# A change to a kernel

A Trainium2 kernel in raw Bass. Each change is traced through the code before it is run; then its result is given, and at the end why.

## The inputs

From the reference program:

~~~python
kernel_name = 'mk_macaron_d2_jaxref_r8_3a67de'
~~~

The reference program's inputs, by name, type and shape:

~~~text
L0_attn_x: float32 [2, 1024, 128]
L0_attn_W_kqv: float32 [384, 128]
L0_attn_W_proj: float32 [128, 128]
L0_attn_q_norm_w: float32 [8]
L0_attn_k_norm_w: float32 [8]
L0_ffn_w_qr: float32 [4, 128]
L0_ffn_w_kvr: float32 [4, 128]
L0_ffn_w_q: float32 [4, 512, 128]
L0_ffn_w_kv: float32 [4, 1024, 128]
L0_ffn_w_out: float32 [4, 128, 512]
L0_ffn_null_kv: float32 [2, 4, 8, 1, 64]
L0_ffn_null_token: float32 [1, 1, 128]
L1_attn_Wq: float32 [128, 128]
L1_attn_Wk: float32 [128, 128]
L1_attn_Wv: float32 [128, 128]
L1_attn_Wp: float32 [128, 128]
L1_attn_bp: float32 [128]
L1_attn_conv_w: float32 [128, 3]
L1_attn_conv_b: float32 [128]
L1_ffn_ln_w: float32 [128]
L1_ffn_Wg: float32 [128, 8]
L1_ffn_bg: float32 [8]
L1_ffn_W1a: float32 [8, 128, 512]
L1_ffn_b1a: float32 [8, 512]
L1_ffn_W1b: float32 [8, 128, 512]
L1_ffn_b1b: float32 [8, 512]
L1_ffn_W2: float32 [8, 512, 128]
L1_ffn_b2: float32 [8, 128]
~~~

## The kernel

This version passes the check below. Parts that the changes do not touch are left out, as marked.

~~~python
from contextlib import ExitStack
import concourse.bass as bass
from concourse import mybir
P, LOG_P = 128, 7
B, T, D = 2, 1024, 128
NT = B * T // P
TB = T // P
HALF = 512
SEG = T // 4
spot = lambda t: (t % 2, 32 * (t % (T // P) // 2) + 16 * (t // (T // P)))
NC = B * T // HALF
G, NQ, NK, FH, FDH = 4, 128, 64, 8, 64
# ... lines 13 to 30 left out
E_, F_ = 8, 512
# ... lines 32 to 38 left out
LOWEST = -3.0e38
C_ID, C_IOTA, C_ROW1, C_SPARE, C_K, C_ISQ, C_ISK, C_I8 = 0, 128, 256, 257, 258, 259, 260, 261
C_MASK, C_COS, C_SIN = 272, 400, 464
C_UPPER, C_N = 528, 656
AW_KQV, AW_PROJ, AW_NW, AW_NWT, AW_N = 0, 384, 512, 528, 530
# ... lines 44 to 52 stand in the diff
    for n in range(NNARROW):
        order.append((HT * NWIDE + n, 1))
        for _ in range(RUNS[n] if n < len(RUNS) else 0):
            order.append((HT * wide, HT))
            wide += 1
    return order
TILES = _tiles()
NTILE = len(TILES)
COLS, PICKS = HT * NWIDE + NNARROW, 2 * NT
# ... lines 62 to 64 left out
RC_NARROW = RC_WIDE + NTILE
RC_HALF = RC_NARROW + NTILE
RC_COL = RC_HALF + NTILE
RC_SPARE = RC_COL + COLS
RC_TOK = RC_SPARE + COLS
RC_MTOK = RC_TOK + PICKS
RC_N = RC_MTOK + PICKS
# ... lines 72 to 77 stand in the diff
by_act = lambda t: t % 2 == 1
KEYS_DVE = (4, 9, 14)
KEYS_ACT = [t for t in range(NT) if t not in KEYS_DVE]
SIGNALS = {
    "ffn": dict(logits=3, L=1, scaled=2, pos=2, posT=2, S=NT, gather=B, XG=B, sigp=2, expsig=2,
                proj=2 * G, T=G, V=G, st_out=16 * 4, st_in=16, ST=4, score=G * B, shifted=G * B, expd=G * B, rsum=G * B,
                prob=G * B - 1, last_prob=1, PTp=G * B, PT=G * B, outp=G * B, o_high=G * B, o_rest=G * B, O=2 * G * B, scat=NT, shares=1, nulls=2, nullk=B,
# ... lines 85 to 91 stand in the diff
    with ctx:
        sems = {}
        kinds = ["ffn", "attn", "ffn", "moe", "lin", "moe"][start:n_sub]
        last = len(kinds) - 1
        def sem(name, i=None):
            if i is not None and name not in _EVERY and name not in _ROOTS and name != "offset":
                name = f"{kinds[i]}_{name}"
            if name not in sems:
                sems[name] = ctx.enter_context(nc.semaphore(name))
            return sems[name]
        def at(name, i, n):
            if name in _EVERY:
                return sem(name), n + i * _EVERY[name]
            if name in _ROOTS:
                return sem(name), n + sum(B if kind in ("attn", "lin") else 1 for kind in kinds[:i])
            if name == "offset":
                return sem(name), n + sum(dict(attn=0, lin=B).get(kind, 1) for kind in kinds[:i])
            before = kinds[:i].count(kinds[i])
            return sem(name, i), n + (before * SIGNALS[kinds[i]][name] if before else 0)
        def x_of(i, c):
            return (sem("x_chunk"), NC * (i - 1) + c + 1) if i else (sem(f"chunk_in{c}"), 16)
        def landed(n, slots):
            return 16 * sum(TILES[m % NTILE][1] for m in range(n % slots, n + 1, slots))
        def sb(name, shape, dt=F32):
            return ctx.enter_context(nc.sbuf_tensor(name, shape, dt))
        X = sb("X", [P, NT, D])
# ... lines 118 to 126 left out
        stats = sb("stats", [P, NT, 6])
# ... lines 128 to 145 left out
        ps = ctx.enter_context(nc.psum_tensor("ps", [P, 8, HALF], F32))
        def carve(sizes, space=None):
            at, views = 0, {}
            carve.at = {}
            space = arena[:, :] if space is None else space
# ... lines 151 to 158 left out
        ident = consts[:, C_ID:C_ID + P]
# ... lines 160 to 166 left out
        S = rounded("S", carve.at["S"], [P, B, TB, SLOTS])
# ... lines 168 to 183 left out
        L, LW, GT, EQ, CE = (v[k] for k in ("L", "LW", "GT", "EQ", "CE"))
# ... lines 185 to 189 left out
        before, whole = L[:, SEG:SEG + P], L[:, SEG + P:SEG + 2 * P]
        whole32 = LW[:, SEG:SEG + 32]
        spread = GT[:, SEG:2 * SEG].rearrange("p (u r) -> p u r", r=32)
        L, LW, GT, EQ, CE = (x[:, 0:SEG] for x in (L, LW, GT, EQ, CE))
# ... lines 194 to 237 left out
        units, nwide, nodd, cwide, codd, cnarrow, step, over_ = (v["expert"][:, E_ * n:E_ * (n + 1)] for n in range(8))
# ... lines 239 to 257 left out
        yf = v["yf"].rearrange("p (t k d) -> p t k d", t=NT, k=2)
# ... lines 259 to 274 left out
        assert sorted((qc, kt) for qc, kts in ORDER for kt in kts) == [(qc, kt) for qc in range(QC) for kt in range(4 * qc + 4)]
# ... lines 276 to 304 left out
        def _(sp):
            for t in range(4):
                sp.dma_start(X[:, 4 * t:4 * t + 4, :], a["x"][:, 4 * t:4 * t + 4, :]).then_inc(sem(f"chunk_in{t}"), 16)
# ... lines 308 to 325 left out
            def attn(i):
                if i:
                    sp.wait_ge(*x_of(i, NC - 1))
                for b in range(B):
                    ts = slice(T * b, T * (b + 1))
# ... lines 331 to 339 left out
                    for hg in range(NHG):
# ... lines 341 to 343 left out
                        for k, dst in enumerate((Qs, Ks)):
                            src = scr[k].rearrange("(h r d) m t -> (r d m) h t", r=2, d=AD)
                            sp.dma_start(dst[:, pair, ts], src[:, pair, ts]).then_inc(sem(stacked(b, hg), i), 16)
                sp.wait_ge(sem("once"), 3)
                unbounded = sp.value_load(flag[0:1, 0:1], min_val=0, max_val=1)
                with sp.If(unbounded > 0):
                    for b in range(B):
                        ts = slice(T * b, T * (b + 1))
                        sp.wait_ge(*at("mx", i, 2 * b + 2))
                        for c in range(3):
                            sp.dma_start(scr_m[c, :, ts], msp[0:AH, c, :]).then_inc(sem("scrm", i), 16)
# ... lines 355 to 359 left out
            def moe(i):
                before = kinds[:i].count("moe")
                if i:
                    sp.wait_ge(*x_of(i, NC - 1))
# ... lines 364 to 371 left out
                for j in range(NTILE):
                    slot = (before * NTILE + j) % WSLOT
                    if j == EARLY:
                        sp.wait_ge(sem(f"xt_in{before * NTILE % XSLOT}"), landed(before * NTILE, XSLOT))
# ... lines 376 to 382 left out
                for c in range(NC):
                    sp.dma_start(yf[:, 4 * c:4 * c + 4].rearrange("p t k d -> p t (k d)"),
                                 yd[HALF * 2 * c:HALF * 2 * (c + 1), :].rearrange("(t p k) d -> p t (k d)", p=P, k=2)
                                 ).then_inc(sem(f"chunk_in{c}"), 16)
# ... lines 387 to 401 left out
            for c in range(NC):
                sp.wait_ge(*x_of(last + 1, c))
                sp.dma_start(out[:, 4 * c:4 * c + 4, :], X[:, 4 * c:4 * c + 4, :]).then_inc(sem("stored"), 16)
            sp.wait_ge(sem("stored"), 16 * NC)
        @block.gpsimd
        def _(pool):
            nc.gpsimd.memset(warm[:, :], 1.0).then_inc(sem("warm"), 1)
            pool.wait_ge(sem("const_in"), 32)
            nc.gpsimd.tensor_scalar(centre, ident, -1.0 / D, None, ALU.add).then_inc(sem("warm"), 1)
            def ffn(i):
                if i == 0:
                    nc.gpsimd.memset(nullvo[:, :, :], 0.0).then_inc(sem("warm"), 1)
                else:
                    pool.wait_ge(*x_of(i, NC - 1))
                for c in range(NC):
                    pool.wait_ge(*at("xn_high", i, 2 * c + 2))
                    ts = slice(4 * c, 4 * c + 4)
# ... lines 419 to 426 left out
                for n, t in enumerate(KEYS_ACT):
# ... lines 428 to 430 left out
                    nc.gpsimd.tensor_tensor(KD[:, n % 8], iota1[:, 0:NK].unsqueeze(1).broadcast_to([P, G, NK]),
                                            posT[:, j, r + G:r + 2 * G].unsqueeze(2).broadcast_to([P, G, NK]),
                                            ALU.subtract).then_inc(sem("kdiff", i), 1)
# ... lines 434 to 439 left out
                nc.gpsimd.tensor_tensor(X[:, :, :], X[:, :, :], Xn[:, :, :], ALU.add).then_inc(sem("nulls", i), 1)
# ... lines 441 to 468 left out
            def lin(i):
                if i:
                    pool.wait_ge(*x_of(i, NC - 1))
# ... lines 472 to 478 left out
            def attn(i):
                if i:
                    pool.wait_ge(*x_of(i, NC - 1))
# ... lines 482 to 496 left out
            def moe(i):
                before = kinds[:i].count("moe")
                def gather(j):
                    slot = (before * NTILE + j) % XSLOT
# ... lines 501 to 509 left out
                nc.gpsimd.tensor_scalar(tsel[:, 0, :], route[:, RC_HALF:RC_HALF + NTILE], over_[:, 0:1], None, ALU.is_ge)
                tiles_of = route[:, RC_WIDE:RC_WIDE + 2 * NTILE].rearrange("p (k j) -> p k j", k=2)
                nc.gpsimd.tensor_tensor(big, tiles_of.unsqueeze(1).broadcast_to([P, E_, 2, NTILE]),
                                        ends_.broadcast_to([P, E_, 2, NTILE]), ALU.subtract).then_inc(sem("passed", i), 1)
# ... lines 514 to 519 left out
                nc.gpsimd.tensor_tensor(tsel[:, 1, :], big[:, 0, 1, :], big[:, 0, 0, :], ALU.subtract).then_inc(sem("passed", i), 1)
# ... lines 521 to 525 left out
                nc.gpsimd.tensor_scalar(tab, big[:, 0, 0, :], float(E_ - 1), 0.0, ALU.min, ALU.add).then_inc(sem("table", i), 1)
# ... lines 527 to 530 left out
                for j in range(NTILE):
                    if j + XSLOT - 1 < NTILE:
                        gather(j + XSLOT - 1)
                    if j == 0:
                        pool.wait_ge(*at("index", i, 2))
                    slot = (before * NTILE + j) % YSLOT
                    pool.wait_ge(*at("y", i, j + 1))
                    col, width = TILES[j]
                    for h in range(width):
# ... lines 540 to 550 stand in the diff
        def _(dve):
            chain = dict(dve_chain=0, maxima_chain=0)
            def link(ins, name="dve_chain"):
                chain[name] += 1
                ins.then_inc(sem(name), 1)
                dve.wait_ge(sem(name), chain[name])
            def row_stats(c, i):
                for t in range(4 * c, 4 * c + 4):
                    ins = nc.vector.bn_stats(stats[:, t, :], X[:, t, :])
                link(ins)
                for t in range(4 * c, 4 * c + 4):
                    ins = nc.vector.bn_aggr(mv[:, t, :], stats[:, t, :])
                link(ins)
                if kinds[i] in ("attn", "lin"):
                    if c == 1:
                        variance(i, 0)
                    if c == 2:
                        inverse_root(i, 0)
                        if kinds[i] == "lin":
                            offsets(i, 0)
                            scaled_rows(i, 0)
                    if c == 3:
                        variance(i, 1)
                        if kinds[i] == "lin":
                            inverse_root(i, 1)
                            offsets(i, 1)
                            scaled_rows(i, 1)
                elif c == NC - 1:
                    variance(i, None)
                    inverse_root(i, None)
                    if kinds[i] == "ffn":
                        spread_roots(i)
                    offsets(i, None)
            def tiles(b):
                return range(NT) if b is None else range(TB * b, TB * (b + 1))
            def of_batch(b):
                ts = slice(tiles(b)[0], tiles(b)[-1] + 1)
                return [mv[:, ts, 1]] + [rt[:, k, ts] for k in range(4)]
            def variance(i, b):
                v, var, root, r, w = of_batch(b)
                if kinds[i] == "moe":
# ... lines 592 to 605 left out
                nc.vector.tensor_copy(spread.rearrange("p u (b r) -> p u b r", b=B),
                                      rt[:, 2, :].rearrange("p (b u) -> p u b", b=B).unsqueeze(3).broadcast_to([P, TB, B, 16])
                                      ).then_inc(sem("scaled", i), 1)
            def offsets(i, b):
                ts = slice(tiles(b)[0], tiles(b)[-1] + 1)
                nc.vector.scalar_tensor_tensor(out=rt[:, 3, ts], in0=mv[:, ts, 0], scalar=-1.0, in1=rt[:, 2, ts],
                                               op0=ALU.mult, op1=ALU.mult).then_inc(sem("offset", i), 1)
            def scaled_rows(i, b):
                for t in tiles(b):
                    if not by_act(t):
                        nc.vector.tensor_scalar(Xn[:, t, :], X[:, t, :], mv[:, t, 0:1], rt[:, 2, t:t + 1],
                                                ALU.subtract, ALU.mult).then_inc(sem("xn", i), 1)
            def score_bound():
                dve.wait_ge(sem("smallw_in"), 48)
                link(nc.vector.tensor_tensor(bound[:, 0:AD], attw[:, AW_NW:AW_NW + AD],
                                             attw[:, AW_NW + AD:AW_NW + 2 * AD], ALU.mult))
                link(nc.vector.tensor_reduce(bound[:, AD:AD + 1], bound[:, 0:AD], AX.X, ALU.max,
# ... lines 623 to 628 left out
            def ffn(i):
                if i == 0:
                    dve.wait_ge(sem("const_in"), 32)
                link(nc.vector.tensor_reduce(whole32, ident.rearrange("p (s r) -> p r s", r=32), AX.X, ALU.add))
                four = whole32.unsqueeze(1).broadcast_to([P, 4, 32])
                nc.vector.tensor_copy(whole.rearrange("p (s r) -> p s r", r=32), four)
                nc.vector.tensor_tensor(before.rearrange("p (s r) -> p s r", r=32),
# ... lines 636 to 661 left out
                nc.vector.tensor_reduce(sm[:, 0:1], GT[:, 0:NQ], AX.X, ALU.min)
                link(nc.vector.tensor_reduce(sm[:, 1:2], GT[:, NQ:NQ + NK], AX.X, ALU.min))
# ... lines 664 to 671 left out
                link(nc.vector.tensor_tensor(sm[:, 12:13], consts[:, C_K:C_K + 1], sm[:, 8:9], ALU.subtract))
# ... lines 673 to 697 left out
                        ).then_inc(sem("S", i), 1)
# ... lines 699 to 785 left out
                for c in range(NC):
                    dve.wait_ge(*at("scat", i, 4 * (c + 1)))
                    for j in range(4):
                        summed = ps[:, j, 0:D] if c == 0 else ps[:, (6, 4, 6)[c - 1] + j // 2, 256 * (j % 2):256 * (j % 2) + D]
                        ins = nc.vector.scalar_tensor_tensor(out=X[:, 4 * c + j, :], in0=summed,
                                                             scalar=shares[:, 1, 4 * c + j:4 * c + j + 1],
                                                             in1=X[:, 4 * c + j, :], op0=ALU.mult, op1=ALU.add)
                    ins.then_inc(sem("x_chunk"), 1)
                    dve.wait_ge(*x_of(i + 1, c))
                    if i < last:
                        row_stats(c, i + 1)
            def moe(i):
                before = kinds[:i].count("moe")
# ... lines 799 to 809 left out
                for k in range(2):
                    link(nc.vector.tensor_reduce(top[:, k, :], lg, AX.X, ALU.max))
                    link(nc.vector.tensor_tensor(eq_, lg, wide(top[:, k, :]), ALU.is_equal))
                    link(nc.vector.tensor_tensor(eq_, eq_, backwards, ALU.mult))
                    link(nc.vector.tensor_reduce(rev, eq_, AX.X, ALU.max))
# ... lines 815 to 819 left out
                nc.vector.tensor_tensor(gw[:, 0, :], top[:, 1, :], top[:, 0, :], ALU.subtract).then_inc(sem("pick", i), 1)
# ... lines 821 to 830 left out
                nc.vector.tensor_reduce(nwide, full[:, :, 1::HT], AX.X, ALU.add)
                link(nc.vector.tensor_reduce(units, full, AX.X, ALU.add))
                link(nc.vector.scalar_tensor_tensor(out=nodd, in0=nwide, scalar=-float(HT), in1=units, op0=ALU.mult, op1=ALU.add))
                nc.vector.tensor_tensor_scan(cwide, nwide, nwide, 0.0, ALU.add, ALU.max)
                link(nc.vector.tensor_tensor_scan(codd, nodd, nodd, 0.0, ALU.add, ALU.max))
                link(nc.vector.tensor_scalar(over_, cwide[:, E_ - 1:E_].broadcast_to([P, E_]), -float(NWIDE), 0.0, ALU.add, ALU.max))
# ... lines 837 to 848 stand in the diff
                link(nc.vector.tensor_tensor(re_, re_, lg, ALU.add))
                link(nc.vector.tensor_tensor(q_, oh, re_.unsqueeze(1).broadcast_to([P, 2, NT, E_]), ALU.mult))
                link(nc.vector.tensor_reduce(qv, q_.rearrange("p k t e -> p (k t) e"), AX.X, ALU.add))
                link(nc.vector.tensor_copy(place, qv))
                link(nc.vector.tensor_scalar(col, place, LOG_P, None, ALU.arith_shift_right))
                nc.vector.scalar_tensor_tensor(out=low, in0=col, scalar=-float(P), in1=qv, op0=ALU.mult, op1=ALU.add
# ... lines 855 to 859 left out
                for n in range(PICKS):
# ... lines 861 to 863 left out
                    if n % (PICKS // 4) == PICKS // 4 - 1:
                        ins.then_inc(sem("rows", i), 1)
# ... lines 866 to 876 left out
                def hidden(j):
                    slot, rows = (before * NTILE + j) % WSLOT, P * TILES[j][1]
                    for f in range(FT):
                        k = FT * j + f
                        dve.wait_ge(*at("silu", i, k + 1))
                        nc.vector.scalar_tensor_tensor(out=hT[:, j % 2, f, 0:rows], in0=ps[:, 3 + k % 3, 0:rows],
                                                       scalar=raw[:, slot, EW_BB + f:EW_BB + f + 1], in1=sl[:, k % 3, 0:rows],
                                                       op0=ALU.add, op1=ALU.mult).then_inc(sem("h", i), 1)
                def rows_out(j):
                    n = before * NTILE + j
# ... lines 887 to 894 left out
                    dve.wait_ge(*at("down", i, j + 1))
# ... lines 896 to 898 left out
                    nc.vector.tensor_tensor(y, ps[:, 7 if j == NTILE - 1 else 6, 0:P * width].rearrange("p (h d) -> p h d", h=width),
                                            raw[:, wslot, EW_B2:EW_B2 + D].unsqueeze(1).broadcast_to([P, width, D]), ALU.add
                                            ).then_inc(sem("sum", i), 1)
                    dve.wait_ge(*at("sum", i, j + 1))
                    nc.vector.tensor_tensor(y, y, wt[:, 2, 0:width].unsqueeze(2).broadcast_to([P, width, D]),
                                            ALU.mult).then_inc(sem("y", i), 1)
                for j in range(NTILE + 1):
                    if j < NTILE:
                        hidden(j)
# ... lines 908 to 916 stand in the diff
            def lin(i):
                def local(b):
                    ts = slice(T * b, T * (b + 1))
                    dve.wait_ge(*at("xT", i, 2 * b + 2))
                    link(nc.vector.tensor_scalar(loc[:, ts], XT[:, ts], linc[:, LC_CW + 1:LC_CW + 2], linc[:, LC_CB:LC_CB + 1],
# ... lines 922 to 940 left out
                for c in range(NC):
                    dve.wait_ge(*at("qexp", i, c + 1))
                    sl_ = slice(HALF * c, HALF * (c + 1))
# ... lines 944 to 964 left out
                for c in range(NC):
                    dve.wait_ge(*at("lproj", i, c + 1))
                    xs = X[:, 4 * c:4 * c + 4, :]
                    nc.vector.tensor_tensor(xs, xs, ps[:, c, :].rearrange("p (t d) -> p t d", t=4), ALU.add
                                            ).then_inc(sem("x_chunk"), 1)
                    dve.wait_ge(*x_of(i + 1, c))
                    if i < last:
                        row_stats(c, i + 1)
            def attn(i):
                dve.wait_ge(sem("smallw_in"), 48)
                def square_sums(t):
                    dve.wait_ge(*at("sq", i, t + 1))
                    nc.vector.tensor_reduce(ss[:, t, :], sq[:, t % 2, :].rearrange("p (h d) -> p h d", d=AD),
                                            AX.X, ALU.add).then_inc(sem("ss", i), 1)
# ... lines 979 to 1008 left out
                def rest_of(n):
                    parts, ts, k = parts_of(n)
# ... lines 1011 to 1014 left out
                    nc.vector.scalar_tensor_tensor(out=rest[:, n % 2, :], in0=ps[:, n % 4, :],
                                                   scalar=attw[:, AW_NWT + k:AW_NWT + k + 1], in1=parts[:, 0, ts],
                                                   op0=ALU.mult, op1=ALU.subtract).then_inc(sem("rest", i), 1)
                def third_part(n):
                    parts, ts, k = parts_of(n)
# ... lines 1020 to 1053 left out
                def row_maxima(b):
# ... lines 1055 to 1073 left out
                    link(nc.vector.tensor_tensor(mrest[0:AH, :], two, msp[0:AH, 0, :], ALU.subtract), "maxima_chain")
                    link(nc.vector.tensor_copy(msp[0:AH, 1, :], mrest[0:AH, :]), "maxima_chain")
                    nc.vector.tensor_tensor(msp[0:AH, 2, :], mrest[0:AH, :], msp[0:AH, 1, :], ALU.subtract
# ... lines 1077 to 1083 left out
                def add_projected(c):
                    dve.wait_ge(*at("aproj", i, c + 1))
                    xs = X[:, 4 * c:4 * c + 4, :]
                    nc.vector.tensor_tensor(xs, xs, ps[:, AP_BANK[c], :].rearrange("p (t d) -> p t d", t=4), ALU.add
                                            ).then_inc(sem("x_chunk"), 1)
                    dve.wait_ge(*x_of(i + 1, c))
                    if i < last:
                        row_stats(c, i + 1)
# ... lines 1092 to 1110 left out
            for c in range(NC):
                dve.wait_ge(sem(f"chunk_in{c}"), 16)
                row_stats(c, 0)
            dve.wait_ge(sem("const_in"), 32)
            nc.vector.tensor_copy(identb[:, :], ident).then_inc(sem("once"), 1)
            nc.vector.tensor_copy(upper[:, :], consts[:, C_UPPER:C_UPPER + P])
            for i, kind in enumerate(kinds):
                {"ffn": ffn, "moe": moe, "lin": lin, "attn": attn}[kind](i)
        @block.scalar
        def _(act):
# ... lines 1121 to 1124 left out
            def roots(i, b):
                ts = slice(0, NT) if b is None else slice(TB * b, TB * (b + 1))
                act.wait_ge(*at("var", i, (b or 0) + 1))
                nc.scalar.activation(rt[:, 1, ts], rt[:, 0, ts], ACT.Sqrt).then_inc(sem("std", i), 1)
            def transposed(i, c):
                act.wait_ge(*at("xnTp", i, c + 1))
                ts = slice(HALF * c, HALF * (c + 1))
                nc.scalar.activation(XT[:, ts], ps[:, c, :], ACT.Copy).then_inc(sem("xT", i), 1)
# ... lines 1133 to 1138 stand in the diff
                nc.scalar.activation(wg, wg, ACT.Copy, scale=moec[:, MC_LNW:MC_LNW + 1]).then_inc(sem("centred"), 1)
                act.wait_ge(sem("centre"), 2)
                nc.scalar.activation(attw[:, AW_KQV:AW_KQV + 3 * D], ps[:, 6, 0:3 * D], ACT.Copy).then_inc(sem("centred"), 1)
                act.wait_ge(sem("centre"), 3)
                nc.scalar.activation(wg, ps[:, 7, 0:E_], ACT.Copy).then_inc(sem("centred"), 1)
            def ffn(i):
                preload(ACT.Sqrt)
                for c in range(NC):
                    if i == 0 and c == 1:
                        act.wait_ge(sem("centre"), 1)
                        nc.scalar.activation(wrc[:, :], ps[:, 6, 0:48], ACT.Copy).then_inc(sem("centred"), 1)
# ... lines 1150 to 1155 left out
                nc.scalar.activation(GT[0:64], ps[0:64, 6, 0:SEG], ACT.Copy)
                act.wait_ge(*at("logits", i, 2))
                nc.scalar.activation(GT[64:96], ps[64:96, 4, 0:SEG], ACT.Copy)
                nc.scalar.activation(GT[96:128], ps[96:128, 5, 0:SEG], ACT.Copy).then_inc(sem("L", i), 1)
                act.wait_ge(*at("offset", i, 1))
                def folded(n):
                    act.wait_ge(sem("folds"), n + 1)
                    bank = 2 * (n % 2)
                    nc.scalar.activation((wqk, wvo)[n // G][:, n % G].rearrange("p (e r) d -> p r e d", r=2),
                                         ps[:, bank:bank + 2, :].rearrange("p r (e d) -> p r e d", e=ET), ACT.Copy
                                         ).then_inc(sem("folded"), 1)
                for c in range(NC):
# ... lines 1168 to 1171 left out
                    nc.scalar.activation(XnP[0][:, 4 * c:4 * c + 4], Xn[:, 4 * c:4 * c + 4], ACT.Copy
# ... lines 1173 to 1175 left out
                if i == 0:
# ... lines 1177 to 1180 left out
                    nc.scalar.activation(nullqk[:, :], ps[:, 7, 64:64 + G * FH], ACT.Copy).then_inc(sem("folded"), 1)
                    act.wait_ge(sem("folds"), 2 * G + 2)
                    act.wait_ge(sem("warm"), 3)
                    nc.scalar.activation(nullvo[0:FH].rearrange("p g d -> p (g d)"), ps[0:FH, 0, :], ACT.Copy
# ... lines 1185 to 1197 left out
                for b in range(B):
                    act.wait_ge(*at("gather", i, b + 1))
                    nc.scalar.activation(XQ[:, b, :], ps[:, 2 * b, :], ACT.Copy)
                    nc.scalar.activation(XK[:, :, b, :], ps[:, 2 * b + 1, 0:G * NK].rearrange("p (g k) -> p g k", g=G),
                                         ACT.Copy).then_inc(sem("XG", i), 1)
# ... lines 1203 to 1227 left out
                def evac_PT(n):
# ... lines 1229 to 1234 left out
                    nc.scalar.activation(PTn[0:FH, n % 2, :], ps[0:FH, 5, 0:NQ], ACT.Copy).then_inc(sem("PT", i), 1)
# ... lines 1236 to 1247 left out
            def attn(i):
# ... lines 1249 to 1269 left out
                def part(p_, n):
# ... lines 1271 to 1276 left out
                    else:
                        act.wait_ge(*at("rest", i, n + 1))
                        nc.scalar.activation(dst, rest[:, n % 2, :], ACT.Copy).then_inc(sem("part2", i), 1)
# ... lines 1280 to 1306 left out
            def moe(i):
                before = kinds[:i].count("moe")
# ... lines 1309 to 1335 left out
                def rows_in(j):
# ... lines 1337 to 1339 left out
                    rows = P * TILES[j][1]
                    nc.scalar.activation(xTt[:, j % 2, 0:rows], ps[:, 7, 0:rows], ACT.Copy, scale=moec[:, MC_LNW:MC_LNW + 1]
                                         ).then_inc(sem("xt", i), 1)
                rows_in(0)
                for j in range(NTILE):
                    slot, n = (before * NTILE + j) % WSLOT, (before * NTILE + j) // WSLOT
                    act.wait_ge(sem(f"w_in{slot}"), 16 * (n + 1))
                    for f in range(FT):
                        k = FT * j + f
                        act.wait_ge(*at("up", i, k + 1))
                        if k >= 3:
                            act.wait_ge(*at("h", i, k - 2))
                        rows = P * TILES[j][1]
                        nc.scalar.activation(sl[:, k % 3, 0:rows], ps[:, k % 3, 0:rows], ACT.Silu,
# ... lines 1354 to 1365 stand in the diff
                def keys_values(c):
                    act.wait_ge(*at("lkvp", i, c + 1))
                    if c >= 2:
                        act.wait_ge(*at("lk", i, c - 1))
                    nc.scalar.activation(e2[:, c % 2], four(c, 4)[:, :, 0:D], ACT.Exp)
                    nc.scalar.activation(lV[:, 4 * c:4 * c + 4, 0:D], four(c, 4)[:, :, D:2 * D], ACT.Copy)
                    nc.scalar.activation(r2_[:, c % 2], four(c, 4)[:, :, 0:D], ACT.Relu).then_inc(sem("krelu", i), 1)
                normal_batch(0)
# ... lines 1374 to 1387 left out
                for c in range(NC):
# ... lines 1389 to 1391 left out
                    nc.scalar.activation(AT[:, c % 2], ps[:, 4 + 2 * (c % 2), :], ACT.Copy).then_inc(sem("AT", i), 1)
            for i, kind in enumerate(kinds):
                {"ffn": ffn, "moe": moe, "lin": lin, "attn": attn}[kind](i)
        @block.tensor
        def _(pe):
            mm = nc.tensor.matmul
            def transpose_chunk(i, c):
                rows = Xn if kinds[i] == "lin" else X
                if kinds[i] == "lin":
                    pe.wait_ge(*at("xn", i, 2 * c + 2))
                    pe.wait_ge(*at("xn_act", i, 2 * c + 2))
                else:
                    pe.wait_ge(*x_of(i, c))
                for t in range(4):
                    ins = nc.tensor.transpose(ps[:, c, P * t:P * (t + 1)], rows[:, 4 * c + t, :], ident)
                ins.then_inc(sem("xnTp", i), 1)
            def keep_busy(bank, n):
                for _ in range(n):
                    mm(ps[:, bank, 0:P], ident, ident, start=True, stop=True)
            def normalising(i, n):
                if i:
                    pe.wait_ge(*x_of(i, NC - 1))
                keep_busy(7, n)
            def ffn(i):
                of_row = (wrc[:, 16:48], wrc[:, 0:32])
                def logits(bank, q, b):
                    return mm(ps[32 * q:32 * q + 32, bank, 0:SEG], of_row[b], XT[:, T * b + SEG * q:T * b + SEG * (q + 1)],
                              start=(b == 0), stop=(b == B - 1))
                for c in range(NC):
                    transpose_chunk(i, c)
                    if i == 0 and c == 0:
                        pe.wait_ge(sem("warm"), 2)
                        mm(ps[:, 6, 0:48], centre, wr[:, :], start=True, stop=True).then_inc(sem("centre"), 1)
# ... lines 1425 to 1444 left out
                def fold(n):
# ... lines 1446 to 1452 left out
                    for e in range(ET):
                        for r in range(2):
                            rows = slice(64 * r, 64 * r + 64)
# ... lines 1456 to 1458 left out
                if i == 0:
# ... lines 1460 to 1469 left out
                    mm(ps[:, 7, 0:E_], centre, moec[:, MC_WG:MC_WG + E_], start=True, stop=True).then_inc(sem("centre"), 1)
# ... lines 1471 to 1479 left out
                mm(ps[:, 5, SEG + 2:SEG + 4], before, sm[:, 4:6], start=True, stop=True).then_inc(sem("posT", i), 1)
# ... lines 1481 to 1503 left out
                for b in range(B):
                    for j in range(TB):
# ... lines 1506 to 1509 left out
                        pe.wait_ge(*at("Sk", i, sum(m <= t for m in KEYS_ACT)))
# ... lines 1511 to 1617 left out
                pe.wait_ge(*x_of(i + 1, 1))
                chunk(3, 6)
            def attn(i):
# ... lines 1621 to 1703 left out
                def pv(s_):
# ... lines 1705 to 1711 left out
                    if 0 in kts and u - 2 in ADD_AT:
                        pe.wait_ge(*x_of(i + 1, ADD_AT.index(u - 2)))
# ... lines 1714 to 1746 left out
            def moe(i):
                before = kinds[:i].count("moe")
# ... lines 1749 to 1763 left out
                mm(ps[:, 6, 0:(NT + 1) * E_], upper[:, :], Mb[:, :, :], start=True, stop=False)
                for t in range(NT):
                    ins = mm(ps[:, 6, E_ * (t + 1):E_ * (NT + 1)], ones[:, :], Mb[:, t:t + 1, :].broadcast_to([P, NT - t, E_]),
                             start=False, stop=t == NT - 1)
                ins.then_inc(sem("rank", i), 1)
                keep_busy(0, 24)
                pe.wait_ge(*at("columns", i, 2))
                for n in range(PICKS):
                    if n % (PICKS // 4) == 0:
                        pe.wait_ge(*at("rows", i, n // (PICKS // 4) + 1))
                        pe.wait_ge(*at("act_rows", i, sum(m < n + PICKS // 4 for m in PICK_ACT)))
                    k = n // NT
                    ins = mm(ps[:, 5, COLS * k:COLS * (k + 1)], Af[:, n, :], Ef[:, n, :], start=n % NT == 0, stop=n % NT == NT - 1)
                ins.then_inc(sem("rank", i), 1)
                pe.wait_ge(*at("index", i, 1))
                keep_busy(0, 12)
                def rows_in(j):
                    slot = (before * NTILE + j) % XSLOT
                    pe.wait_ge(sem(f"xt_in{slot}"), landed(before * NTILE + j, XSLOT))
                    if j:
                        pe.wait_ge(*at("xt", i, j))
                    for h in range(TILES[j][1]):
                        ins = nc.tensor.transpose(ps[:, 7, P * h:P * (h + 1)], xt[:, slot, h, 0:D], ident)
                    ins.then_inc(sem("xtp", i), 1)
                def up(j):
                    slot, n = (before * NTILE + j) % WSLOT, (before * NTILE + j) // WSLOT
                    rows = P * TILES[j][1]
                    pe.wait_ge(sem(f"w_in{slot}"), 16 * (n + 1))
                    pe.wait_ge(*at("xt", i, j + 1))
                    for f in range(FT):
# ... lines 1794 to 1796 left out
                        for bank, w in ((k % 3, EW_A), (3 + k % 3, EW_B)):
                            ins = mm(ps[:, bank, 0:rows], raw[:, slot, w + P * f:w + P * (f + 1)], xTt[:, j % 2, 0:rows],
                                     start=True, stop=True)
                        ins.then_inc(sem("up", i), 1)
                def down(j):
                    slot = (before * NTILE + j) % WSLOT
                    pe.wait_ge(*at("h", i, FT * (j + 1)))
                    bank = 7 if j == NTILE - 1 else 6
                    if j and bank == 6:
                        pe.wait_ge(*at("y", i, j))
                    for h in range(TILES[j][1]):
                        for f in range(FT):
                            ins = mm(ps[:, bank, D * h:D * (h + 1)], hT[:, j % 2, f, P * h:P * (h + 1)],
                                     raw[:, slot, EW_2 + D * f:EW_2 + D * (f + 1)], start=(f == 0), stop=(f == FT - 1))
                    ins.then_inc(sem("down", i), 1)
                rows_in(0)
                for j in range(NTILE + 1):
                    if j < NTILE:
                        up(j)
                    if j + 1 < NTILE:
# ... lines 1817 to 1822 stand in the diff
                keep_busy(7, 9)
                pe.wait_ge(sem("smallw_in"), 48)
                for c in range(NC + 1):
                    if c < NC:
                        transpose_chunk(i, c)
                    if not c:
                        continue
# ... lines 1830 to 1832 left out
                    for t in range(4):
                        ins = mm(four(c - 1, 4)[:, t, :], XT[:, P * (4 * c - 4 + t):P * (4 * c - 3 + t)],
                                 linc[:, LC_WKV:LC_WKV + 2 * D], start=True, stop=True)
                    ins.then_inc(sem("lkvp", i), 1)
                for c in range(NC):
                    mm(ps[:, c, :], linc[:, LC_WQ:LC_WQ + D], XT[:, HALF * c:HALF * (c + 1)], start=True, stop=True
# ... lines 1839 to 1841 left out
                for b in range(B):
                    for j in range(TB):
# ... lines 1844 to 1846 left out
                        ins = mm(ps[:, 6 + b, 0:D + 1], lK[:, t, :], lV[:, t, :], start=(j == 0), stop=(j == TB - 1))
                    ins.then_inc(sem("state", i), 1)
                pe.wait_ge(*at("local", i, B))
                for c in range(NC):
                    pe.wait_ge(*at("lq", i, c + 1))
                    for t in range(4):
                        mm(ps[:, c, P * t:P * (t + 1)], loc[:, P * (4 * c + t):P * (4 * c + t + 1)],
                           linc[:, LC_WP:LC_WP + D], start=t == 0, stop=False)
                def turned_back(c):
                    pe.wait_ge(*at("A", i, c + 1))
                    for t in range(4):
                        ins = nc.tensor.transpose(ps[:, 4 + 2 * (c % 2), P * t:P * (t + 1)], A[:, 4 * c + t, :], ident)
                    ins.then_inc(sem("ATp", i), 1)
                def projected(c):
                    pe.wait_ge(*at("AT", i, c + 1))
                    for t in range(4):
                        ins = mm(ps[:, c, P * t:P * (t + 1)], AT[:, c % 2, P * t:P * (t + 1)],
                                 linc[:, LC_WP:LC_WP + D], start=False, stop=t == 3)
                    ins.then_inc(sem("lproj", i), 1)
                for c in range(NC):
# ... lines 1867 to 1871 left out
                    for t in range(4):
                        ins = mm(numer(c)[:, t // 2, t % 2, :], lqT[:, P * (4 * c + t):P * (4 * c + t + 1)], KV[:, c // 2, :],
# ... lines 1874 to 1907 left out
def _layout(np, **i):
# ... lines 1909 to 1951 left out
    for h in range(FH):
        rows = slice(FDH * (h % 2), FDH * (h % 2 + 1))
# ... lines 1954 to 1998 left out
~~~

## The check

Each version is built for the chip and then run in the instruction-level simulator with its race detector on. The run must end, and the outputs must be finite and agree with the reference within bounds. A version can fail by a data race, a semaphore race, a deadlock, NaN or inf, wrong values, a read of memory that it has not written, or a refusal by the build. The simulator fills memory that was never written with NaN and refuses most reads of bytes that still belong to an earlier tile. The race detector takes semaphore waits and drains, with what follows from them, as order. Queue order serves between TensorE's matmuls and transposes, except in the row-tile case below; on another engine it does not order a compute instruction's write after an earlier compute instruction's read, whatever the distance. It also counts as data races, when nothing orders them, two engines on one PSUM bank and 32-partition quadrant, reads included; two matmuls from different row tiles of one tiling mode into one bank and quadrant; and two Pool instructions in which different Q7 cores both read or both write the same 16 partitions, the cores being counted from each operand's start partition. A wait on an engine's compute instruction covers its earlier compute instructions. Most reads of SBUF or PSUM bytes last written under another tensor's name are refused, padding included.

## Change 1, to the kernel above

~~~diff
--- before.py
+++ after.py
@@ -44,9 +44,9 @@
 MC_LNW, MC_BG, MC_WG, MC_N = 0, 1, 9, 17
 TS, ROWS = 256, B * T
 HT, MAXT = TS // P, ROWS // P
-NWIDE, NNARROW = ROWS * 2 // TS, E_
-assert (2 * ROWS - E_) // P + E_ <= HT * NWIDE + NNARROW - 1
-RUNS = (16, 0, 0, 0, 0, 0, 0)
+NWIDE, NNARROW = ROWS * 2 // TS, E_ - 1
+assert (2 * ROWS - E_) // P + E_ <= HT * NWIDE + NNARROW
+RUNS = (16, 0, 0, 0, 0, 0)
 assert sum(RUNS) == NWIDE and len(RUNS) == NNARROW - 1
 def _tiles():
     wide, order = 0, []
@@ -72,6 +72,7 @@
 EW_A, EW_B, EW_2, EW_BA, EW_BB, EW_B2, EW = 0, 512, 1024, 1536, 1540, 1544, 1672
 PICK_ACT = tuple(n for n in range(PICKS) if n % 16 in (5, 6, 7, 14, 15))
 WSLOT, XSLOT, YSLOT, EARLY = 6, 6, 3, 2
+SUMMED = ((1, 2, 3), (2, 3))
 LC_WQ, LC_WKV, LC_WP, LC_BP, LC_CW, LC_CB, LC_MASK, LC_HEADS, LC_N = 0, 128, 384, 512, 640, 643, 644, 772, 788
 _EVERY = dict(xnTp=NC, xT=NC)
 _ROOTS = ("var", "std", "rstd")
@@ -85,7 +86,7 @@
                 xn_high=2 * NC, xn_parts=NC, posTs=1, kdiff=len(KEYS_ACT), kabs=len(KEYS_ACT), Sk=len(KEYS_ACT), sig=2),
     "moe": dict(gatep=1, pick=2, rank=2, columns=2, distance=len(PICK_ACT), act_rows=len(PICK_ACT), rows=4, index=2, counts=1, passed=8, expgap=2, mix=1, table=1,
                 stored_rows=16 * NC, xtp=NTILE, xt=NTILE, up=NTILE * FT, silu=NTILE * FT, h=NTILE * FT,
-                down=NTILE, sum=NTILE, y=NTILE, ysum=NC),
+                down=NTILE, sum=NTILE, y=NTILE, ysum=NC - 1),
 }
 def build(nc, a, out, n_sub, start=0):
     ctx = ExitStack()
@@ -540,11 +541,6 @@
                         nc.gpsimd.indirect_dma_start(
                             out=yd, out_offset=bass.IndirectOffsetOnAxis(ap=dest[:, col + h:col + h + 1], axis=0),
                             in_=y_[:, slot, h, :], in_offset=None).then_inc(sem(f"y_out{slot}"), 16)
-                for c in range(NC):
-                    ts = slice(4 * c, 4 * c + 4)
-                    pool.wait_ge(sem(f"chunk_in{c}"), 16 * (before + 2))
-                    nc.gpsimd.tensor_tensor(yf[:, ts, 0, :], yf[:, ts, 0, :], yf[:, ts, 1, :], ALU.add
-                                            ).then_inc(sem("ysum", i), 1)
             for i, kind in enumerate(kinds):
                 {"ffn": ffn, "lin": lin, "attn": attn, "moe": moe}[kind](i)
         @block.vector
@@ -837,12 +833,13 @@
                 nc.vector.scalar_tensor_tensor(out=cnarrow, in0=over_, scalar=float(HT), in1=codd, op0=ALU.mult, op1=ALU.add
                                                ).then_inc(sem("counts", i), 1)
                 dve.wait_ge(*at("counts", i, 1))
-                nc.vector.tensor_tensor(step, cnarrow, nodd, ALU.subtract)
+                nc.vector.tensor_tensor(units, cnarrow, nodd, ALU.subtract)
                 link(nc.vector.tensor_tensor(first, cwide, nwide, ALU.subtract))
-                link(nc.vector.scalar_tensor_tensor(out=step, in0=cwide, scalar=-float(HT), in1=step, op0=ALU.mult, op1=ALU.add))
+                link(nc.vector.scalar_tensor_tensor(out=step, in0=cwide, scalar=-float(HT), in1=units, op0=ALU.mult, op1=ALU.add))
                 nc.vector.tensor_scalar(step, step, float(P), float(NWIDE * TS), ALU.mult, ALU.add)
                 link(nc.vector.scalar_tensor_tensor(out=re_, in0=over(first, NT), scalar=float(TS), in1=rank_,
                                                     op0=ALU.mult, op1=ALU.add))
+                nc.vector.scalar_tensor_tensor(out=step, in0=units, scalar=float(NNARROW), in1=step, op0=ALU.is_lt, op1=ALU.mult)
                 link(nc.vector.scalar_tensor_tensor(out=lg, in0=over(cwide, NT), scalar=float(TS), in1=re_,
                                                     op0=ALU.mult, op1=ALU.is_le))
                 link(nc.vector.tensor_tensor(lg, lg, over(step, NT), ALU.mult))
@@ -908,9 +905,12 @@
                     if j:
                         rows_out(j - 1)
                 for c in range(NC):
-                    dve.wait_ge(*at("ysum", i, c + 1))
-                    x_chunk = X[:, 4 * c:4 * c + 4, :]
-                    nc.vector.tensor_tensor(x_chunk, x_chunk, yf[:, 4 * c:4 * c + 4, 0, :], ALU.add).then_inc(sem("x_chunk"), 1)
+                    if c not in SUMMED[before]:
+                        x_chunk = X[:, 4 * c:4 * c + 4, :]
+                        dve.wait_ge(sem(f"chunk_in{c}"), 16 * (before + 2))
+                        link(nc.vector.tensor_tensor(x_chunk, x_chunk, yf[:, 4 * c:4 * c + 4, 0, :], ALU.add))
+                        nc.vector.tensor_tensor(x_chunk, x_chunk, yf[:, 4 * c:4 * c + 4, 1, :], ALU.add
+                                                ).then_inc(sem("x_chunk"), 1)
                     dve.wait_ge(*x_of(i + 1, c))
                     if i < last:
                         row_stats(c, i + 1)
@@ -1133,6 +1133,11 @@
             def normal_row(t):
                 return nc.scalar.activation(Xn[:, t, :], X[:, t, :], ACT.Identity, scale=rt[:, 2, t:t + 1],
                                             bias=rt[:, 3, t:t + 1])
+            def summed(i, c):
+                act.wait_ge(*at("ysum", i, c))
+                act.wait_ge(*x_of(i + 1, c - 1))
+                nc.scalar.activation(X[:, 4 * c:4 * c + 4, :].rearrange("p t d -> p (t d)"), ps[:, c, :], ACT.Copy
+                                     ).then_inc(sem("x_chunk"), 1)
             def centred_weights():
                 act.wait_ge(sem("smallw_in"), 48)
                 wg = moec[:, MC_WG:MC_WG + E_]
@@ -1354,12 +1359,21 @@
                                              bias=raw[:, slot, EW_BA + f:EW_BA + f + 1]).then_inc(sem("silu", i), 1)
                     if j + 1 < NTILE:
                         rows_in(j + 1)
+                if i == last:
+                    for c in SUMMED[before]:
+                        summed(i, c)
+                else:
+                    summed(i, 1)
+                    summed(i, 2)
             def lin(i):
                 act.wait_ge(sem("smallw_in"), 48)
                 preload(ACT.Sqrt)
                 def normal_batch(b):
                     roots(i, b)
+                    if b == 0 and kinds[i - 1] == "moe":
+                        summed(i - 1, 3)
                     act.wait_ge(*at("offset", i, b + 1))
+                    act.wait_ge(*x_of(i, 2 * b + 1))
                     for t in range(TB * b, TB * (b + 1)):
                         if by_act(t):
                             normal_row(t).then_inc(sem("xn_act", i), 1)
@@ -1817,6 +1831,16 @@
                         rows_in(j + 1)
                     if j:
                         down(j - 1)
+                for c in SUMMED[before]:
+                    mm(ps[:, c, :], ident, X[:, 4 * c:4 * c + 4, :], start=True, stop=False)
+                keep_busy(0, 18 + 4 * before)
+                told = 0
+                for c in SUMMED[before]:
+                    pe.wait_ge(sem(f"chunk_in{c}"), 16 * (before + 2))
+                    mm(ps[:, c, :], ident, yf[:, 4 * c:4 * c + 4, 0, :], start=False, stop=False)
+                    mm(ps[:, c, :], ident, yf[:, 4 * c:4 * c + 4, 1, :], start=False, stop=True
+                       ).then_inc(sem("ysum", i), c - told)
+                    told = c
             def lin(i):
                 if i:
                     pe.wait_ge(*x_of(i, 1))
~~~

### Trace

1. Hunks in order.
- `NNARROW` 8→7, `RUNS` six long: `NTILE` 24→23, `COLS` 40→39.
- New `SUMMED`; `ysum` total 4→3.
- Pool: the loop adding the `yf` halves goes, with its `chunk_in` waits and `ysum` increments.
- DVE routing: the narrow start goes into `units`; a new instruction masks `step`.
- DVE tail: adds both `yf` halves to `X` for chunks outside `SUMMED`.
- ACT: `summed` copies bank `c` to `X` and increments `x_chunk`; it is called in `moe` and `lin`; one new `x_chunk` wait.
- PE: three identity matmuls per chunk into banks 1 to 3, `keep_busy(0, …)`, `ysum` increments.

The `moe` layers are i=3 (`before`=0) and i=5 (`before`=1, last); `lin` is i=4.

2. Capacity. (4096−8)//128+8 = 39 ≤ 32+7; `sum(RUNS)`=16 and `len(RUNS)`=6, so both asserts hold. Can an expert need narrow column 7, which no longer exists? That takes `nodd`=1 with start 7, so `cnarrow`=8.
- `over_`=1: 34 wide units plus 6 odd ones make 40 > 39, impossible. `over_`=2 gives 36+4, and `over_`=3 gives 38+2, both 40.
- `over_`=0: all eight experts are odd, the total is even and at most 38, so at most 15 wide tiles are taken. The affected expert is 7. `units < 7` is false, `step` becomes 0, and its rows stay at `cwide*TS` onward, a free wide tile. Pool clamps `tab` with `min` at `E_ - 1`, which fits expert 7 owning that tile.
- An expert with start 7 and `nodd`=0 has no row for which `lg` is 1.

The placement stays inside 39 columns. The Pool table lines between the printed ones are left out.

3. DVE routing order. `units` was last read in the linked instruction that makes `nodd`, so the overwrite follows a wait. `link(… first …)` covers the write of `units`, since a wait covers earlier instructions of the engine. The linked `step` instruction reads it next. `tensor_scalar(step, step, …)` is covered by the link on `re_`. The new masking instruction reads and writes `step` after that link, and the link on `lg` covers it before `tensor_tensor(lg, lg, over(step, NT))`. No printed line reads `units` later; any other reader would be in omitted lines.

4. `COLS`=39. The matmul outputs are `ps[:, 5, 0:39]` and `ps[:, 5, 39:78]`, fp32 and element-aligned. The two groups run one after the other, so the second `start` clears bits only of a finished group. The dtype of `Af` and `Ef` is left out. With `NTILE`=23 the second layer starts at slot 23 % 6 = 5; `landed` and `(before * NTILE + j) // WSLOT` take the running index, so the counts follow. The `y_out` waits are in omitted lines.

5. `ysum`. For i=3 the increments are 1, 1, 1 and ACT waits for 1, 2, 3. For i=5 the base is 3; `told`=0 gives increments 2 then 1, so values 5 and 6, and `at("ysum", 5, c)` asks 3+2 and 3+3. One engine increments and the numbers meet.

6. `x_chunk`, i=3: `x_of(4, c)` = 13+c. DVE adds chunk 0 and increments to 13. `summed(3, 1)` waits 13 and gives 14; `summed(3, 2)` waits 14 and gives 15; `summed(3, 3)` waits 15 and gives 16. DVE waits 16 before the `lin` increments 17 to 20. For i=5, `x_of(6, c)` = 21+c: DVE gives 21, waits 21, gives 22; ACT waits 22 and gives 23, waits 23 and gives 24. Two engines now increment, but each of these increments stands behind a wait for the one before, so every wait has a single way to be met.

7. Does the deferred `summed(3, 3)` close a cycle? It follows `roots(4, 0)`, which waits on `var`; `variance(i, 0)` is issued in `row_stats(1, 4)`, needing only 14. DVE then waits 15, already issued by ACT before `lin`, takes `inverse_root(4, 0)` from that root, increments `offset`, and waits 16. ACT gives 16 needing `ysum` 3 and 15; PE issues `ysum` 3 before entering `lin`. Nothing waits backward.

8. PSUM entry. Banks 0 to 2 were read by the Silu on ACT, banks 3 to 5 by `hidden` on DVE. The last `down(22)` waits `at("h", i, FT * 23)`, which covers every DVE read, and each `hidden` step waited on `silu`, so the last covers every ACT read. The new matmuls and `keep_busy(0, …)` come after that wait. DVE meanwhile reads only bank 7 in `rows_out(22)`. Banks 0 to 3 are free.

9. Accumulation. `start=True` writes all 512 columns of bank `c`. The Trainium skill, "PSUM — Partial Sum Buffer", states that a first matmul clears the written bits only in the bank holding its output. The `start=True` matmuls of `keep_busy` land in bank 0, which is in neither `SUMMED` list, so banks 1 to 3 accumulate `X` plus both halves. The output is one bank of 512 fp32; the moving operands are SBUF views of 4×128 elements with the partition in dim 0. The declaration of `yf`'s dtype is left out.

10. PSUM exit. ACT reads bank `c` after `ysum` c while PE writes bank c+1, a different bank. In `lin`, `transpose_chunk` writes bank `c` after `xn_act` ≥ 2; every `xn_act` increment follows `summed(3, 3)` on ACT and so covers all three copies. `keep_busy(7, 9)` waits 14, which follows 13, which follows DVE's read of bank 7. The chain holds.

11. `X`. PE's new reads need the previous layer's DVE writes; the `h` wait covers those earlier DVE instructions. ACT's write of chunk `c` follows PE's read through `ysum` and DVE's earlier reads through the `x_chunk` chain. DVE writes chunk 0 (and 1 at i=5), which PE's new matmuls do not read. `row_stats(c)` stands behind `x_of(i + 1, c)`. ACT's `normal_row` reads its own writes: the new wait asks 14 for tiles 0 to 7 and 16 for tiles 8 to 15, exactly the chunks read. SP's stores wait 21 to 24.

12. `yf`. The removed Pool waits reappear at both new readers: `chunk_in{c}` ≥ 32, then 48, on DVE and on PE. The two DVE adds on one chunk are separated by `link`. Pool's `lin` opens with `x_of(4, 3)`=16, which follows `ysum` 3 and hence PE's last read of `yf`. Writes can overlap that read in time, among them that of `scaled_rows(4, 0)`, which writes `Xn` after 15. The placement of `Xn` is left out, but in the passing order that write already preceded the read of `yf` chunk 3 with correct outputs, which an overlap of the two would have spoiled.

13. Weighing. No printed line yields a race, a stuck wait or a misplaced row. What remains open lies in omitted lines: operand dtypes with the odd width 39, and other readers of `units`. The riskiest new access is the first identity matmul into banks 1 to 3, closed by `pe.wait_ge(*at("h", i, FT * (j + 1)))` in `down`. The version should pass.

Verdict before the run: it passes the check (chance of passing: 80 in 100).

### Result

The version passed the check.

## Why change 1 passed

A near version failed with a data race:

~~~text
PsumBankConflict: PSUM bank conflict (core 0): Activation READ(ps) and the earlier DVE READ(ps) both use PSUM bank 1, partitions 0-31, and nothing orders them: the earlier instruction is DVE instruction #963 and engine Activation is only synchronized with DVE instructions through #951.
Prior Instruction I-4902 : DVE BNStats out=[dt.float32@stats_set+42:[[96, 128], [1, 6]]] in=[dt.float32@ps_set+896:[[4096, 128], [1, 128]]]  update:S[dve_chain]++1
Current Instruction I-7061 : ACT Activation wait:S[x_chunk]>=13 out=[dt.float32@X_set+512:[[2048, 128], [1, 512]]] in=[dt.float32@ps_set+512:[[4096, 128], [1, 512]], 0, 1, 0] func=ActivationFunctionType.Copy  update:S[x_chunk]++1
~~~

From that version to this one (the hunks that bear on the fault; 4 others are left out):

~~~diff
--- before.py
+++ after.py
@@ -551,8 +551,7 @@
                 ins.then_inc(sem(name), 1)
                 dve.wait_ge(sem(name), chain[name])
-            def row_stats(c, i, rows=None):
-                rows = X[:, 4 * c:4 * c + 4, :] if rows is None else rows
+            def row_stats(c, i):
                 for t in range(4 * c, 4 * c + 4):
-                    ins = nc.vector.bn_stats(stats[:, t, :], rows[:, t - 4 * c, :])
+                    ins = nc.vector.bn_stats(stats[:, t, :], X[:, t, :])
                 link(ins)
                 for t in range(4 * c, 4 * c + 4):
@@ -908,13 +906,10 @@
                         rows_out(j - 1)
                 for c in range(NC):
-                    if c in SUMMED[before]:
-                        if i < last:
-                            dve.wait_ge(*at("ysum", i, c))
-                            row_stats(c, i + 1, ps[:, c, :].rearrange("p (t d) -> p t d", t=4))
-                        continue
-                    x_chunk = X[:, 4 * c:4 * c + 4, :]
-                    dve.wait_ge(sem(f"chunk_in{c}"), 16 * (before + 2))
-                    link(nc.vector.tensor_tensor(x_chunk, x_chunk, yf[:, 4 * c:4 * c + 4, 0, :], ALU.add))
-                    nc.vector.tensor_tensor(x_chunk, x_chunk, yf[:, 4 * c:4 * c + 4, 1, :], ALU.add).then_inc(sem("x_chunk"), 1)
+                    if c not in SUMMED[before]:
+                        x_chunk = X[:, 4 * c:4 * c + 4, :]
+                        dve.wait_ge(sem(f"chunk_in{c}"), 16 * (before + 2))
+                        link(nc.vector.tensor_tensor(x_chunk, x_chunk, yf[:, 4 * c:4 * c + 4, 0, :], ALU.add))
+                        nc.vector.tensor_tensor(x_chunk, x_chunk, yf[:, 4 * c:4 * c + 4, 1, :], ALU.add
+                                                ).then_inc(sem("x_chunk"), 1)
                     dve.wait_ge(*x_of(i + 1, c))
                     if i < last:
~~~

The exposed place is the exit from banks 1 to 3, where the sums wait in PSUM for the copy into `X` and for the row statistics. In this version only ACT reads those sums, in `summed`. DVE runs `dve.wait_ge(*x_of(i + 1, c))` for every chunk and then `bn_stats(stats[:, t, :], X[:, t, :])` from SBUF, behind the copy's increment (14 for chunk 1 at i=3).

The near version passed `ps[:, c, :]` to `row_stats` behind `at("ysum", i, c)` alone and skipped the `x_chunk` wait with `continue`. ACT and DVE were then both released by `ysum` 1.

The message names the pair. I-4902 reads `ps_set+896`, which is 512+384, the last 128 columns of bank 1, into `stats_set+42`, tile 7. I-7061 reads bank 1 from `ps_set+512` after `x_chunk>=13`. DVE increments 13 on chunk 0, before those statistics, so ACT is ordered only through #951, likely that increment, and not through #963.

The deciding rule is in the message: two engines on one bank and quadrant conflict, even when both read. The Trainium skill, "PSUM — Partial Sum Buffer", agrees, and reports a collision error and mostly wrong data for colliding readers on trn2. Neither version was run on a chip.

The trace in hindsight. Steps 6 and 11 decided it: the `x_chunk` chain, and `row_stats(c)` standing behind `x_of(i + 1, c)`. The trace never stated that ACT is the sole reader of banks 1 to 3, and step 13 named the bank entry as riskiest.

Step 8 is false in "DVE meanwhile reads only bank 7 in `rows_out(22)`": `rows_out(21)` follows `hidden(22)` and reads bank 6, and `down(22)` does not wait on `y`. Banks 0 to 3 stay free.

Steps 2, 3, 4, 9 and 12 rested on left-out lines. The pass settles the dtypes at width 39, later readers of `units` and the `Xn` placement for the simulator. It does not show that the masked `step` case was exercised.

To carry over. When a sum moves into PSUM and more than one consumer needs it, list every engine that reads each bank and find a wait between each pair, readers included; a shared wait on the producer's semaphore orders neither reader against the other.
